# A change to a kernel

A Trainium2 kernel in raw Bass. Each change is traced through the code before it is run; then its result is given, and at the end why.

## The inputs

From the reference program:

~~~python
kernel_name = 'mk_rec_standalone_d1_rec_6c5955'
_drawn_inputs = setup_inputs
def setup_inputs(seed: int = 0):
    np.random.seed(seed)
    _w = jnp.asarray
    def _rec_inputs():
        import jax
        import jax.numpy as jnp
        _rk = jax.random.key(seed)
        r_x = -0.000611745 + 1.00059 * jax.random.normal(jax.random.fold_in(_rk, 1), (1024, 39, 16), jnp.float32)
        return r_x
    r_x = _rec_inputs()
    def _L0_rec_setup():
        import jax, jax.numpy as jnp
        import numpy as np
        F0 = 39
        CIN_SIZES = [128, 128, 128]
        B, D = (4096, 16)
        def _cin_forward(x, weights, biases):
            x0 = x
            xk = x
            fields = [F0] + CIN_SIZES
            outs = []
            for idx, s in enumerate(CIN_SIZES):
                fk = fields[idx]
                w = weights[idx].reshape(F0, fk, s)
                out = jnp.einsum('bid,bjd,ijs->bsd', x0, xk, w) + biases[idx][None, :, None]
                outs.append(out)
                xk = out
            res = jnp.concatenate(outs[1:], axis=1)
            return jnp.sum(res, axis=-1)
        key = jax.random.key(seed)
        ks = jax.random.split(key, 7)
        fields = [F0] + CIN_SIZES
        inp = {'x': jax.random.normal(ks[0], (B, F0, D), dtype=jnp.float32)}
        for i, s in enumerate(CIN_SIZES):
            m = fields[i] * F0
            inp[f'w{i}'] = jax.random.normal(ks[1 + 2 * i], (m, s), dtype=jnp.float32) * (2.0 / (m + s)) ** 0.5
            inp[f'b{i}'] = jax.random.normal(ks[2 + 2 * i], (s,), dtype=jnp.float32) * 0.02
        return inp
    _L0_rec_all = _L0_rec_setup()
    _L0_rec_in = {k: v for k, v in _L0_rec_all.items() if k in ('w0', 'b0', 'w1', 'b1', 'w2', 'b2', )}
    del _L0_rec_all
    return {
        "r_x": r_x,
        "L0_rec_w0": _L0_rec_in["w0"],
        "L0_rec_b0": _L0_rec_in["b0"],
        "L0_rec_w1": _L0_rec_in["w1"],
        "L0_rec_b1": _L0_rec_in["b1"],
        "L0_rec_w2": _L0_rec_in["w2"],
        "L0_rec_b2": _L0_rec_in["b2"],
    }
def setup_inputs(seed=0):
    import zlib
    import numpy as np
    out = dict(_drawn_inputs(seed))
    spreads = {}
    factors = {'L0_rec_b0': 3.951}
    for name, (base, spread) in spreads.items():
        noise = np.random.default_rng([zlib.crc32(name.encode()), seed]).standard_normal(out[name].shape)
        drawn = base * np.exp(spread * noise) if base else spread * noise
        out[name] = jnp.asarray(drawn.astype(out[name].dtype))
    for name, factor in factors.items():
        out[name] = (out[name] * factor).astype(out[name].dtype)
    return out
~~~

## The kernel

This version passes the check below.

~~~python
import concourse.bass as bass
from concourse import mybir
from contextlib import ExitStack
B, F, D, S = 1024, 39, 16, 128
N = B * D
CH = 512
NCH = N // CH
HB = 512
REP = 128 // F
R3 = REP * F
SHIFTS = (F + 1) // 2
EXTRA = 128 - R3
NT = SHIFTS // REP
FORMS = NT // 2
NZ = NT + 1
REST = 2 * (F - FORMS * EXTRA)
RH, RL = 32, 64
RK = RL + REST
NB = N // 128
BPC = CH // 128
GB = 128 // D
FX = F + 1
BATCHES = (40, 40, 40, 8)
ENDS = [sum(BATCHES[:k + 1]) for k in range(len(BATCHES))]
YB = max(BATCHES) * GB
W1P = 4
TAIL = BATCHES[-1] * GB
FIRST = ((0, 1), (1, 2), (2, BPC))
STAGES = [(0, 128 * a, 128 * e) for a, e in FIRST] + [(c, 0, CH) for c in range(1, NCH)]
LEAD = len(FIRST) - 1
NQ = -(-F // 4)
ACT_GROUPS = (1, 3, 6, 8)
RING = 6
ZR = 3
POOL_OPS = 6
SLOTS = BPC * NQ
def fields_of(q):
    return range(4 * q, min(4 * q + 4, F))
def act_groups(b):
    return ACT_GROUPS if b < NB - 1 else ACT_GROUPS[:-1]
def dve_fields(b):
    return [i for q in range(NQ) if q not in act_groups(b) for i in fields_of(q) if i]
ND = len(dve_fields(0))
DVE_AHEAD = {35: 0, 37: 1}
DVE_PAIRS = {5: 2, 7: 3, 14: 4, 17: 5}
PE_PAIRS = {5: 0, 10: 1, 15: 2, 19: 3, 25: 4, 29: 5, 30: NT}
ACT_FORMS = {1: 1, 11: 2, 24: 0}
PE_G = 1
PE_LAYER2 = {14 + n: range(5 * n, min(5 * n + 5, F)) for n in range(8)}
DVE_FIRST = {7: ((1, 0), (1, 1), (1, 2)), 9: ((1, 3), (1, 4), (1, 5), (1, 6))}
PE_FIRST = {8: ((1, 0), (1, 1), (1, 2)), 9: ((1, 3), (1, 4), (1, 5), (1, 6))}
DVE_FIRST.update({11 + t: ((2, t),) for t in range(NZ)})
PE_FIRST.update({12 + t: ((2, t),) for t in range(NZ)})
DVE_FIRST.update({25 + t: ((3, t),) for t in range(NT)})
PE_FIRST.update({27 + t: ((3, t),) for t in range(NZ)})
ACT_REST = (27, 2)
FINE = (0, 1, 2, 3, 4, 5)
ACT_FINE = {39: 0, 2: 1, 9: 2, 12: 3, 18: 4, 21: 5}
DVE_FINE = {0: 0, 4: 1, 10: 2, 15: 3, 20: 4, 24: 5}
SPLIT_FIRST = {10: 1, 19: 2}
ACT_O0 = 3 * NQ + 3
DVE_O0 = 3 * NQ + 5
ACT_Y2 = 22
ACT_WEIGHTS = {0: (3,), 1: (4, 5, 6), 2: (7,), 3: (8, 9)}
DVE_WEIGHTS = {2: 6, 5: 9}
ACT_SUM = 5
ACT_COPY = 3
ACT_X = (22, 12)
STARTS = {c * BPC + a // 128: st for st, (c, a, e) in enumerate(STAGES)}
def made(st, t):
    return min(st, LEAD + 1) * NZ + max(st - LEAD - 1, 0) * NT + t + 1
def fine(st, t):
    return t in FINE and st >= LEAD + 2
def fined(st, t):
    return (st - LEAD - 2) * len(FINE) + FINE.index(t) + 1
def fine_before(st, t):
    k = FINE.index(t)
    return (st, FINE[k - 2]) if k >= 2 else (st - 1, FINE[k - 2])
def used(st, t):
    return st * NZ + t + 1
def lent(st, t):
    return 3 * (st - LEAD - 2) + t // 2 + 1
def batch_of(b):
    k = next(k for k, end in enumerate(ENDS) if b < end)
    return k, b - (ENDS[k] - BATCHES[k])
def w1_part(q):
    return slice(W1P * q, min(W1P * q + W1P, F))
NW = -(-F // W1P)
def macs(g):
    b, q = divmod(g, NQ)
    return b * ND + len([i for i in dve_fields(b) if i < 4 * q + 4])
def taken(g):
    b, q = divmod(g, NQ)
    return b * len(ACT_GROUPS) + len([a for a in act_groups(b) if a <= q])
def turns():
    for b in range(NB):
        for q in range(NQ):
            yield "p", b * NQ + q, b
            if q == PE_G and b >= 2:
                yield "g", b - 2, b
    yield "g", NB - 2, NB - 1
    yield "g", NB - 1, NB - 1
def ring():
    bank, user, last, turn = {}, {}, {}, 0
    for what, n, b in turns():
        if turn == RING - 1 and any(end <= b < end + 3 for end in ENDS):
            turn = 0
        bank[what, n] = turn
        user[what, n] = last.get(turn)
        last[turn] = (what, n, b)
        turn = (turn + 1) % RING
    return bank, user
BANK, USER = ring()
LENT = [[(what, n, b) for what, n, b in turns() if b < end and BANK[what, n] == RING - 1][-1] for end in ENDS]
def cin_kernel(nc: bass.Bass, xp, xq, xr, xt, w0, b0, w1, b1, w2, b2, out, tail):
    f32, f32r = mybir.dt.float32, mybir.dt.float32r
    ALU, ACT = mybir.AluOpType, mybir.ActivationFunctionType
    ctx = ExitStack()
    with ctx:
        def sb(name, shape, dt=f32):
            return ctx.enter_context(nc.sbuf_tensor(name, shape, dt))
        def sem(name):
            return ctx.enter_context(nc.semaphore(name))
        w1h = sb("w1h", [128, F, S], f32r)
        w1l = sb("w1l", [128, F, S], f32r)
        w2s = sb("w2s", [128, F, S])
        w0s = sb("w0s", [128, NZ, S])
        w0r = sb("w0r", [RK, S], f32r)
        bias = sb("bias", [128, 3])
        b2x = sb("b2x", [128, 1])
        b1row = sb("b1row", [128, S])
        b2row = sb("b2row", [TAIL, S])
        xn = sb("xn", [128, 2, BPC, F])
        xd = sb("xd", [128, 2, 2, BPC, GB, FX], f32r)
        xe = sb("xe", [128, 2, 2, BPC, FX], f32r)
        xa = sb("xa", [128, FORMS, CH])
        xs = sb("xs", [128, NT, CH])
        xb = sb("xb", [RK, CH])
        z = sb("z", [128, ZR, CH])
        zfh = sb("zfh", [128, 2, CH], f32r)
        zfl = sb("zfl", [128, 2, CH], f32r)
        w0fh = sb("w0fh", [128, len(FINE), S], f32r)
        w0fl = sb("w0fl", [128, len(FINE), S], f32r)
        zr = sb("zr", [RK, CH], f32r)
        o0h = sb("o0h", [128, 2, CH], f32r)
        o0l = sb("o0l", [128, 2, CH], f32r)
        tm = sb("tm", [128, len(ACT_GROUPS), HB])
        su = sb("su", [128, HB])
        t0 = sb("t0", [128, S])
        hs = sb("hs", [128, 2, S])
        acc = sb("acc", [128, 2, 2, S])
        o1t = sb("o1t", [128, S])
        o1h = sb("o1h", [128, S], f32r)
        o1l = sb("o1l", [128, S], f32r)
        gs = sb("gs", [128, FX, YB])
        y2 = sb("y2", [128, YB])
        y2t = sb("y2t", [TAIL, S])
        y2e = sb("y2e", [TAIL, S])
        w1raw = gs[:, 0:F, 0:S]
        xb0, zb0 = gs[0:REST, 0:BPC, YB - S:YB], gs[0:REST, BPC:2 * BPC, YB - S:YB]
        w0b = tm[:, 0:2, :].rearrange("p a b -> p (a b)")[:, 0:NZ * S].rearrange("p (t s) -> p t s", t=NZ)
        p_p = [ctx.enter_context(nc.psum_tensor(f"p{k}", [128, HB], f32)) for k in range(RING)]
        xa_p = ctx.enter_context(nc.psum_tensor("xa_p", [128, CH], f32))
        o0_p = ctx.enter_context(nc.psum_tensor("o0_p", [128, CH], f32))
        y2_p = p_p[RING - 1]
        w1_in = [sem(f"w1_in{q}") for q in range(NW)]
        w2_in, w0_in, bias_in, b1_in, b2_in = sem("w2_in"), [sem(f"w0_in{k}") for k in range(2)], sem("bias_in"), sem("b1_in"), sem("b2_in")
        tail_ready, last_ready, odd_ready = sem("tail_ready"), sem("last_ready"), sem("odd_ready")
        xn_in = [sem(f"xn_in{k}") for k in range(2)]
        xa_in = [sem(f"xa_in{k}") for k in range(FORMS)]
        ahead_in = sem("ahead_in")
        xa_ready = sem("xa_ready")
        rest_in = [sem(f"rest_in{k}") for k in range(LEAD + 1)]
        first_in = [sem(f"first_in{k}") for k in range(LEAD + 1)]
        xd_in = [sem(f"xd_in{k}") for k in range(2)]
        xs_in, xb_in = [sem(f"xs_in{t}") for t in range(NT)], sem("xb_in")
        w0h_ready, w0r_ready = sem("w0h_ready"), sem("w0r_ready")
        zfh_ready, zfl_ready, w0f_ready = sem("zfh_ready"), sem("zfl_ready"), sem("w0f_ready")
        zh_ready, zr_ready = sem("zh_ready"), sem("zr_ready")
        xd_set, xh_ready, xl_ready = sem("xd_set"), sem("xh_ready"), sem("xl_ready")
        o1h_ready, o1l_ready = sem("o1h_ready"), sem("o1l_ready")
        w0_ready, w1h_ready, b2_ready = sem("w0_ready"), sem("w1h_ready"), sem("b2_ready")
        w1l_ready = [sem(f"w1l_ready{q}") for q in range(NW)]
        z_ready, z_used = sem("z_ready"), sem("z_used")
        o0h_ready, o0l_ready = sem("o0h_ready"), sem("o0l_ready")
        p_ready, mac_done, t_ready, pool_done = sem("p_ready"), sem("mac_done"), sem("t_ready"), sem("pool_done")
        t0_ready = sem("t0_ready")
        g_summed, g_ready = sem("g_summed"), sem("g_ready")
        y2_summed, y2_ready = sem("y2_summed"), sem("y2_ready")
        y1_stored, y2_stored = sem("y1_stored"), sem("y2_stored")
        def low_weights(eng, q):
            eng.wait_ge(w1h_ready, q + 1)
            at = w1_part(q)
            eng.tensor_tensor(w1l[:, at, :], w1raw[:, at, :], w1h[:, at, :].bitcast(f32), ALU.subtract)\
               .then_inc(w1l_ready[q], 1)
        block = ctx.enter_context(nc.Block())
        @block.sync
        def _(sp):
            def load_pairs(st):
                c, a, e = STAGES[st]
                cols = slice(c * CH + a, c * CH + e)
                if c == 0:
                    k = 0 if st else 1
                    if st == 0:
                        sp.dma_start(xa[:, 0:1, a:e], xq[:, 0:1, cols]).then_inc(ahead_in, 16)
                        sp.dma_start(xs[:, 0:2, a:e], xp[:, 0:2, cols]).then_inc(ahead_in, 16)
                    sp.dma_start(xa[:, k:FORMS, a:e], xq[:, k:FORMS, cols]).then_inc(first_in[st], 16)
                    sp.dma_start(xs[:, 2 * k:NT, a:e], xp[:, 2 * k:NT, cols]).then_inc(first_in[st], 16)
                    sp.dma_start(xb0[:, a // S:e // S, :],
                                 xr[0:REST, cols].rearrange("p (k s) -> p k s", s=S)).then_inc(rest_in[st], 16)
                    return
                if c >= 2:
                    sp.wait_ge(zr_ready, c - 1)
                sp.dma_start(xb[:, :], xr[:, cols]).then_inc(xb_in, 16)
                for t in range(NT):
                    k = t // 2
                    sp.wait_ge(z_ready, made(st - 1, 2 * k + 1))
                    if t % 2 == 0:
                        sp.dma_start(xa[:, k, :], xq[:, k, cols]).then_inc(xa_in[k], 16)
                    sp.dma_start(xs[:, t, :], xp[:, t, cols]).then_inc(xs_in[t], 16)
            def load_rows(c):
                if c >= 2:
                    sp.wait_ge(mac_done, macs((c - 1) * BPC * NQ - 1))
                    sp.wait_ge(t_ready, taken((c - 1) * BPC * NQ - 1))
                    sp.wait_ge(xl_ready, c - 1)
                sp.dma_start(xn[:, c % 2, :, :], xt[:, c * BPC:(c + 1) * BPC, :]).then_inc(xn_in[c % 2], 16)
            def load_diagonal(c):
                if c == 0:
                    sp.wait_ge(xd_set, 3)
                if c >= 2:
                    sp.wait_ge(g_summed, (c - 1) * BPC)
                sp.wait_ge(xl_ready, c + 1)
                for b in range(GB):
                    sp.dma_start(xd[D * b:D * b + D, c % 2, :, :, b, :].bitcast(f32),
                                 xe[D * b:D * b + D, c % 2, :, :, :].bitcast(f32)).then_inc(xd_in[c % 2], 16)
            def store_y1(k):
                at, n = (ENDS[k] - BATCHES[k]) * GB, BATCHES[k] * GB
                sp.wait_ge(g_ready, ENDS[k])
                sp.dma_start(out[0:S, at:at + n], gs[:, F, 0:n]).then_inc(y1_stored, 16)
            def store_y2(k):
                at, n = (ENDS[k] - BATCHES[k]) * GB, BATCHES[k] * GB
                sp.wait_ge(y2_ready, k + 1)
                sp.dma_start(out[S:2 * S, at:at + n], y2[:, 0:n]).then_inc(y2_stored, 16)
            load_pairs(0)
            for q in range(NW):
                at = w1_part(q)
                sp.dma_start(w1raw[:, at, :], w1[:, at, :]).then_inc(w1_in[q], 16)
            load_pairs(1)
            load_pairs(2)
            sp.dma_start(b2row[:, :], b2.rearrange("(a s) -> a s", a=1).broadcast_to([TAIL, S])).then_inc(b2_in, 16)
            load_rows(1)
            load_diagonal(0)
            load_pairs(LEAD + 1)
            load_pairs(LEAD + 2)
            load_diagonal(1)
            for c in range(2, NCH):
                load_rows(c)
                if (c - 1) * BPC in ENDS:
                    store_y1(ENDS.index((c - 1) * BPC))
                if c + 1 < NCH:
                    load_pairs(LEAD + c + 1)
                load_diagonal(c)
                if c == 4:
                    sp.dma_start(w2s[:, :, :], w2[:, :, :]).then_inc(w2_in, 16)
                for k, end in enumerate(ENDS):
                    if c - 2 == end // BPC:
                        store_y2(k)
            store_y2(len(ENDS) - 2)
            store_y1(len(ENDS) - 1)
            sp.wait_ge(tail_ready, 1)
            sp.dma_start(tail[:, :], y2t[:, :]).then_inc(y2_stored, 16)
            sp.wait_ge(y1_stored, len(ENDS) * 16)
            sp.wait_ge(y2_stored, len(ENDS) * 16)
        @block.gpsimd
        def _(pool):
            pool.memset(xe[:, :, 0, :, F:FX].bitcast(f32), 1.0).then_inc(xd_set, 1)
            pool.memset(xe[:, :, 1, :, F:FX].bitcast(f32), 0.0).then_inc(xd_set, 1)
            pool.memset(xd[:, :, :, :, :, :].bitcast(f32), 0.0).then_inc(xd_set, 1)
            for q in (1, 3, 5, 7, 8):
                low_weights(pool, q)
            def low_rest(c, sums):
                pool.wait_ge(zh_ready, 2 * c)
                pool.wait_ge(pool_done, sums)
                pool.tensor_tensor(zr[RL:RK, :], xb[RL:RK, :], zr[RL:RK, :].bitcast(f32), ALU.subtract)\
                    .then_inc(zr_ready, 1)
                pool.wait_ge(zr_ready, c)
            def low_sum(b):
                pool.wait_ge(o1h_ready, b + 1)
                pool.wait_ge(pool_done, (b + 1) * POOL_OPS + 1)
                if b:
                    pool.wait_ge(g_summed, b)
                pool.tensor_tensor(o1l[:, :], o1t[:, :], o1h[:, :].bitcast(f32), ALU.subtract).then_inc(o1l_ready, 1)
                pool.wait_ge(o1l_ready, b + 1)
            def low_x(c, sums):
                pool.wait_ge(xh_ready, c + 1)
                pool.wait_ge(pool_done, sums)
                pool.tensor_tensor(xe[:, c % 2, 1, :, 0:F], xn[:, c % 2, :, :],
                                   xe[:, c % 2, 0, :, 0:F].bitcast(f32), ALU.subtract).then_inc(xl_ready, 1)
                pool.wait_ge(xl_ready, c + 1)
            for b in range(NB):
                n = b * POOL_OPS
                pool.wait_ge(t_ready, 4 * b + 2)
                pool.tensor_tensor(su[:, :], tm[:, 0, :], tm[:, 1, :], ALU.add).then_inc(pool_done, 1)
                if b:
                    low_sum(b - 1)
                if b == 0 or b == 3:
                    low_x(b // 3, n + 1)
                elif b % BPC == 1 and 0 < b // BPC < NCH - 1:
                    low_x(b // BPC + 1, n + 1)
                if b % BPC == 0 and 0 < b // BPC < NCH - 1:
                    low_rest(b // BPC + 1, n + 1)
                for k in range(2, len(act_groups(b))):
                    pool.wait_ge(t_ready, 4 * b + k + 1)
                    pool.wait_ge(pool_done, n + k - 1)
                    pool.tensor_tensor(su[:, :], su[:, :], tm[:, k, :], ALU.add).then_inc(pool_done, 1)
                if b == 2:
                    low_rest(1, n + 3)
                n += len(act_groups(b)) - 4
                pool.wait_ge(pool_done, n + 3)
                pool.tensor_tensor(hs[:, :, :].rearrange("p a s -> p (a s)"), su[:, 0:2 * S], su[:, 2 * S:4 * S],
                                   ALU.add).then_inc(pool_done, 1)
                if b == NB - 1:
                    break
                pool.wait_ge(pool_done, n + 4)
                pool.wait_ge(mac_done, (b + 1) * ND)
                pool.tensor_tensor(hs[:, :, :], hs[:, :, :], acc[:, b % 2, :, :], ALU.add).then_inc(pool_done, 1)
                pool.wait_ge(pool_done, n + 5)
                pool.tensor_tensor(o1t[:, :], hs[:, 0, :], hs[:, 1, :], ALU.add).then_inc(pool_done, 1)
        @block.scalar
        def _(act):
            for part, at in enumerate((slice(0, 2), slice(2, NZ))):
                for k, dst in enumerate((w0s, w0b)):
                    act.dma_start(dst[:, at, :], w0[k][:, at, :]).then_inc(w0_in[part], 16)
            with nc.allow_non_contiguous_dma(reason="short bias columns"):
                for k, b in ((0, b0), (2, b2)):
                    act.dma_start(bias[:, k:k + 1], b.rearrange("(s a) -> s a", a=1)).then_inc(bias_in, 16)
            act.dma_start(xn[:, 0, :, :], xt[:, 0:BPC, :]).then_inc(xn_in[0], 16)
            act.dma_start(b1row[:, :], b1.rearrange("(a s) -> a s", a=1).broadcast_to([128, S])).then_inc(b1_in, 16)
            def high_weights(q):
                act.wait_ge(w1_in[q], 16)
                act.activation(w1h[:, w1_part(q), :], w1raw[:, w1_part(q), :], ACT.Copy).then_inc(w1h_ready, 1)
            def split_o0(st):
                c, a, e = STAGES[st]
                act.wait_ge(z_used, used(st, NT))
                act.activation(o0h[:, c % 2, a:e], o0_p[:, a:e], ACT.Identity, bias=bias[:, 0:1]).then_inc(o0h_ready, 1)
            def high_rest(c):
                st = LEAD + c
                act.wait_ge(xb_in, 16 * c)
                act.wait_ge(z_used, used(st - 1, NT))
                act.activation(zr[:, :], xb[:, :], ACT.Square).then_inc(zh_ready, 1)
                act.wait_ge(zh_ready, 2 * c - 1)
                act.activation(xb[RL:RK, :], xb[RL:RK, :], ACT.Square).then_inc(zh_ready, 1)
            def copy_form(st, k):
                c = st - LEAD
                act.wait_ge(xa_in[k], 16 * c)
                if c > 2 or k:
                    act.wait_ge(z_ready, made(st, 2 * k - 1) if k else made(st - 1, NT - 1))
                act.activation(xa_p[:, :], xa[:, k, :], ACT.Copy).then_inc(xa_ready, 1)
            def high_pairs(st, t):
                n = fined(st, t)
                act.wait_ge(z_ready, made(st, t))
                if n > 2:
                    act.wait_ge(z_used, used(*fine_before(st, t)))
                act.activation(zfh[:, n % 2, :], z[:, (st * NT + t) % ZR, :], ACT.Copy).then_inc(zfh_ready, 1)
            def scale_first(b):
                g = b * NQ
                act.wait_ge(p_ready, g + 1)
                if b:
                    act.wait_ge(mac_done, (b - 1) * ND + 2)
                act.activation(t0[:, :], p_p[BANK["p", g]][:, 0:S], ACT.Copy, scale=xn[:, b // BPC % 2, b % BPC, 0:1])\
                   .then_inc(t0_ready, 1)
            def scale_group(b, q):
                g, k = b * NQ + q, ACT_GROUPS.index(q)
                if b:
                    act.wait_ge(pool_done, (b - 1) * POOL_OPS + max(k, 1))
                elif k == 0:
                    act.wait_ge(w0_ready, 3)
                act.wait_ge(p_ready, g + 1)
                for j, i in enumerate(fields_of(q)):
                    mul = act.activation(tm[:, k, S * j:S * j + S], p_p[BANK["p", g]][:, S * j:S * j + S], ACT.Copy,
                                         scale=xn[:, b // BPC % 2, b % BPC, i:i + 1])
                mul.then_inc(t_ready, 1)
            def high_sum(b):
                act.wait_ge(pool_done, (b + 1) * POOL_OPS)
                if b:
                    act.wait_ge(g_summed, b)
                    act.wait_ge(o1l_ready, b)
                act.activation(o1h[:, :], o1t[:, :], ACT.Copy).then_inc(o1h_ready, 1)
            def high_x(c):
                act.wait_ge(xn_in[c % 2], (c // 2 + 1) * 16)
                if c >= 2:
                    act.wait_ge(xd_in[c % 2], c // 2 * 16 * GB)
                act.activation(xe[:, c % 2, 0, :, 0:F], xn[:, c % 2, :, :], ACT.Copy).then_inc(xh_ready, 1)
            def copy_g(b):
                k, n = batch_of(b)
                if k and n == 0:
                    act.wait_ge(y1_stored, k * 16)
                act.wait_ge(g_summed, b + 1)
                at = n * GB
                act.activation(gs[:, :, at:at + GB], p_p[BANK["g", b]][:, 0:GB * FX].rearrange("p (b f) -> p f b", b=GB),
                               ACT.Copy).then_inc(g_ready, 1)
            def finish_y2(k):
                act.wait_ge(y2_summed, k + 1)
                if k == 0:
                    act.wait_ge(b2_ready, 1)
                else:
                    act.wait_ge(y2_stored, k * 16)
                n = BATCHES[k] * GB
                act.activation(y2[:, 0:n], y2_p[:, 0:n], ACT.Identity, bias=b2x[:, 0:1]).then_inc(y2_ready, 1)
            for q in range(3):
                high_weights(q)
            act.wait_ge(bias_in, 32)
            split_o0(0)
            for c in range(NCH):
                act.wait_ge(xn_in[c % 2], (c // 2 + 1) * 16)
                for slot in range(SLOTS):
                    b, q = c * BPC + slot // NQ, slot % NQ
                    if slot == ACT_Y2 and c * BPC in ENDS:
                        finish_y2(ENDS.index(c * BPC))
                    if c == 0 and slot in SPLIT_FIRST:
                        split_o0(SPLIT_FIRST[slot])
                    if c == 0 and slot in ACT_WEIGHTS:
                        for k in ACT_WEIGHTS[slot]:
                            high_weights(k)
                    if c == 0 and slot == 5:
                        act.wait_ge(w0_ready, 3)
                        act.activation(w0r[:, :], w0s[0:RK, NT, :], ACT.Copy).then_inc(w0h_ready, 1)
                        for k, t in enumerate(FINE):
                            act.activation(w0fh[:, k, :], w0s[:, t, :], ACT.Copy).then_inc(w0h_ready, 1)
                    ahead = LEAD + c + 1 + (slot >= 3 * NQ)
                    if slot in ACT_FINE and LEAD + 1 < ahead <= LEAD + NCH - 1:
                        high_pairs(ahead, ACT_FINE[slot])
                    if slot in ACT_FORMS or c == 0 and slot == 34:
                        k = ACT_FORMS.get(slot, 0) if c else 0
                        form = LEAD + c + 1 + (k == 0)
                        if (c or slot == 34) and LEAD + 1 < form < LEAD + NCH:
                            copy_form(form, k)
                    if slot == ACT_REST[c > 0] and c + 1 < NCH:
                        high_rest(c + 1)
                    if q == ACT_COPY and b >= 2:
                        if b == 2:
                            for k in range(NW):
                                act.wait_ge(w1l_ready[k], 1)
                        copy_g(b - 2)
                    if q == ACT_SUM and b:
                        high_sum(b - 1)
                    if slot == 5 and c == 0:
                        high_x(0)
                    if slot == ACT_X[c > 0] and c + 1 < NCH:
                        high_x(c + 1)
                    if q == 0:
                        scale_first(b)
                    if q in act_groups(b):
                        scale_group(b, q)
                    if slot == ACT_O0 and c + 1 < NCH:
                        split_o0(LEAD + c + 1)
            copy_g(NB - 2)
            copy_g(NB - 1)
            act.wait_ge(y2_summed, len(ENDS))
            act.activation(y2e[:, :], y2_p[TAIL:2 * TAIL, 0:S], ACT.Copy).then_inc(odd_ready, 1)
        @block.vector
        def _(dve):
            def make_pairs(st, t):
                v = st * NT + t
                c, a, e = STAGES[st]
                if st == 0 and t == 0:
                    dve.wait_ge(ahead_in, 32)
                if c == 0 and t == (0 if st else 2):
                    dve.wait_ge(first_in[st], 32)
                if t == NT:
                    dve.wait_ge(rest_in[st], 16)
                    at = slice(a // S, e // S)
                    dve.tensor_tensor(zb0[:, at, :], xb0[:, at, :], xb0[:, at, :], ALU.mult).then_inc(z_ready, 1)
                    return
                if c:
                    dve.wait_ge(xs_in[t], 16 * c)
                if c == 1 and t % 2 == 0:
                    dve.wait_ge(xa_in[t // 2], 16 * c)
                elif c and t % 2 == 0:
                    dve.wait_ge(xa_ready, lent(st, t))
                if v >= ZR:
                    user = divmod(v - ZR, NT)
                    if fine(*user):
                        dve.wait_ge(zfl_ready, fined(*user))
                    else:
                        dve.wait_ge(z_used, used(*user))
                of = xa[:, t // 2, a:e] if c < 2 else xa_p[:, :]
                dve.tensor_tensor(z[:, v % ZR, 0:e - a], of, xs[:, t, a:e], ALU.mult)\
                   .then_inc(z_ready, 1)
            def split_low(st):
                c, a, e = STAGES[st]
                dve.wait_ge(o0h_ready, st + 1)
                dve.scalar_tensor_tensor(out=o0l[:, c % 2, a:e], in0=o0_p[:, a:e], scalar=bias[:, 0:1],
                                         in1=o0h[:, c % 2, a:e].bitcast(f32), op0=ALU.add, op1=ALU.subtract)\
                   .then_inc(o0l_ready, 1)
            def low_pairs(st, t):
                n = fined(st, t)
                dve.wait_ge(zfh_ready, n)
                if n > 2:
                    dve.wait_ge(z_used, used(*fine_before(st, t)))
                dve.tensor_tensor(zfl[:, n % 2, :], z[:, (st * NT + t) % ZR, :], zfh[:, n % 2, :].bitcast(f32), ALU.subtract)\
                   .then_inc(zfl_ready, 1)
            def mac_group(b, q):
                g = b * NQ + q
                dve.wait_ge(p_ready, g + 1)
                for j, i in enumerate(fields_of(q)):
                    if i == 0:
                        continue
                    n = dve_fields(b).index(i)
                    src, dst = p_p[BANK["p", g]][:, S * j:S * j + S], acc[:, b % 2, n % 2, :]
                    if n == 0 and b >= 2:
                        dve.wait_ge(pool_done, (b - 2) * POOL_OPS + 5)
                    if n == 0:
                        dve.wait_ge(t0_ready, b + 1)
                    if n >= 2:
                        dve.wait_ge(mac_done, b * ND + n - 1)
                    dve.scalar_tensor_tensor(out=dst, in0=src, scalar=xn[:, b // BPC % 2, b % BPC, i:i + 1],
                                             in1=dst if n >= 2 else t0[:, :] if n else b1row[:, :],
                                             op0=ALU.mult, op1=ALU.add).then_inc(mac_done, 1)
            dve.wait_ge(w0_in[0], 32)
            def pair_weights(a, e):
                dve.tensor_tensor(w0s[:, a:e, :], w0s[:, a:e, :], w0b[:, a:e, :], ALU.add).then_inc(w0_ready, 1)
            pair_weights(0, 2)
            make_pairs(0, 0)
            make_pairs(0, 1)
            dve.wait_ge(w0_in[1], 32)
            pair_weights(2, 4)
            make_pairs(0, 2)
            pair_weights(4, NZ)
            for t in range(3, NZ):
                make_pairs(0, t)
            low_weights(dve, 0)
            dve.wait_ge(bias_in, 32)
            split_low(0)
            for q in (2, 4):
                low_weights(dve, q)
            dve.tensor_scalar(b2x[:, :], bias[:, 2:3], float(D), None, ALU.mult).then_inc(b2_ready, 1)
            dve.wait_ge(b1_in, 16)
            for c in range(NCH):
                dve.wait_ge(xn_in[c % 2], (c // 2 + 1) * 16)
                for slot in range(SLOTS):
                    if c == 0:
                        if slot == 13:
                            dve.wait_ge(w0h_ready, 1 + len(FINE))
                            for k, t in enumerate(FINE):
                                dve.tensor_tensor(w0fl[:, k, :], w0s[:, t, :], w0fh[:, k, :].bitcast(f32), ALU.subtract)\
                                   .then_inc(w0f_ready, 1)
                            dve.tensor_tensor(w0r[RH:RH + REST, :], w0s[RH:RH + REST, NT, :],
                                              w0r[RH:RH + REST, :].bitcast(f32), ALU.subtract).then_inc(w0r_ready, 1)
                        if slot in DVE_WEIGHTS:
                            low_weights(dve, DVE_WEIGHTS[slot])
                        for st, t in DVE_FIRST.get(slot, ()):
                            make_pairs(st, t)
                        if slot in SPLIT_FIRST:
                            split_low(SPLIT_FIRST[slot])
                    elif slot in DVE_PAIRS and c + 1 < NCH:
                        make_pairs(LEAD + c + 1, DVE_PAIRS[slot])
                    if slot in DVE_AHEAD and c + 2 < NCH:
                        make_pairs(LEAD + c + 2, DVE_AHEAD[slot])
                    if c and slot in DVE_FINE and c + 1 < NCH:
                        low_pairs(LEAD + c + 1, DVE_FINE[slot])
                    if slot == DVE_O0 and c + 1 < NCH:
                        split_low(LEAD + c + 1)
                    b, q = c * BPC + slot // NQ, slot % NQ
                    if q not in act_groups(b):
                        mac_group(b, q)
            dve.wait_ge(pool_done, (NB - 1) * POOL_OPS + 3)
            dve.wait_ge(mac_done, (NB - 1) * ND + len(dve_fields(NB - 1)))
            dve.tensor_tensor(hs[:, :, :], hs[:, :, :], acc[:, (NB - 1) % 2, :, :], ALU.add).then_inc(last_ready, 1)
            dve.wait_ge(last_ready, 1)
            dve.wait_ge(o1l_ready, NB - 1)
            dve.wait_ge(g_summed, NB - 1)
            dve.tensor_tensor(o1h[:, :], hs[:, 0, :], hs[:, 1, :], ALU.add).then_inc(o1h_ready, 1)
            dve.tensor_tensor(o1t[:, :], hs[:, 0, :], hs[:, 1, :], ALU.add).then_inc(last_ready, 1)
            dve.wait_ge(last_ready, 2)
            dve.wait_ge(o1h_ready, NB)
            dve.tensor_tensor(o1l[:, :], o1t[:, :], o1h[:, :].bitcast(f32), ALU.subtract).then_inc(o1l_ready, 1)
            dve.wait_ge(b2_in, 16)
            dve.wait_ge(y2_summed, len(ENDS))
            dve.scalar_tensor_tensor(out=y2t[:, :], in0=b2row[:, :], scalar=float(D), in1=y2_p[0:TAIL, 0:S],
                                     op0=ALU.mult, op1=ALU.add).then_inc(last_ready, 1)
            dve.wait_ge(last_ready, 3)
            dve.wait_ge(odd_ready, 1)
            dve.tensor_tensor(y2t[:, :], y2t[:, :], y2e[:, :], ALU.add).then_inc(tail_ready, 1)
        @block.tensor
        def _(pe):
            def layer0(st, t):
                v = st * NT + t
                c, a, e = STAGES[st]
                if t == NT and c:
                    pe.wait_ge(zr_ready, c)
                    if c == 1:
                        pe.wait_ge(w0r_ready, 1)
                    pe.matmul(o0_p[:, a:e], w0r[:, :], zr[:, a:e], start=False, stop=True).then_inc(z_used, 1)
                    return
                if fine(st, t):
                    k, n = FINE.index(t), fined(st, t) % 2
                    pe.wait_ge(zfl_ready, fined(st, t))
                    if fined(st, t) == 1:
                        pe.wait_ge(w0f_ready, len(FINE))
                    if t == 0:
                        pe.wait_ge(o0l_ready, st)
                    pe.matmul(o0_p[:, a:e], w0fh[:, k, :], zfh[:, n, a:e], start=(t == 0), stop=False)
                    pe.matmul(o0_p[:, a:e], w0fl[:, k, :], zfh[:, n, a:e], start=False, stop=False)
                    pe.matmul(o0_p[:, a:e], w0fh[:, k, :], zfl[:, n, a:e], start=False, stop=False).then_inc(z_used, 1)
                    return
                pe.wait_ge(z_ready, made(st, t))
                if t == 0 and st:
                    pe.wait_ge(o0l_ready, st)
                at, rows = (w0s[:, t, :], z[:, v % ZR, 0:e - a]) if t < NT else (w0s[0:REST, t, :], zb0[:, a // S:e // S, :])
                to = o0_p[:, a:e] if t < NT else o0_p[:, a:e].rearrange("p (k s) -> p k s", s=S)
                pe.matmul(to, at, rows, start=(t == 0), stop=(t == NT)).then_inc(z_used, 1)
            def consumed(what, n, b):
                if what == "g":
                    pe.wait_ge(g_ready, n + 1)
                elif n % NQ in act_groups(b):
                    pe.wait_ge(t_ready, taken(n))
                else:
                    pe.wait_ge(mac_done, macs(n))
            def place(what, n, b):
                if USER[what, n] is not None:
                    consumed(*USER[what, n])
                    k = len([end for end in ENDS if end <= b])
                    if BANK[what, n] == RING - 1 and k and USER[what, n][2] < ENDS[k - 1]:
                        pe.wait_ge(y2_ready, k)
                return p_p[BANK[what, n]]
            def group(b, q):
                g, c = b * NQ + q, b // BPC
                if b < 1:
                    pe.wait_ge(w1h_ready, fields_of(q)[-1] // W1P + 1)
                    pe.wait_ge(w1l_ready[fields_of(q)[-1] // W1P], 1)
                if q == 0 and b in STARTS:
                    pe.wait_ge(o0h_ready, STARTS[b] + 1)
                    pe.wait_ge(o0l_ready, STARTS[b] + 1)
                cols = slice(b % BPC * 128, b % BPC * 128 + 128)
                high, low = o0h[:, c % 2, cols], o0l[:, c % 2, cols]
                fs = slice(fields_of(q)[0], fields_of(q)[-1] + 1)
                dst = place("p", g, b)[:, 0:S * len(fields_of(q))]
                wh, wl = (w[:, fs, :].rearrange("p i s -> p (i s)") for w in (w1h, w1l))
                pe.matmul(dst, high, wh, start=True, stop=False)
                pe.matmul(dst, high, wl, start=False, stop=False)
                pe.matmul(dst, low, wh, start=False, stop=True).then_inc(p_ready, 1)
            def g_sum(b):
                c, k = b // BPC, b % BPC
                pe.wait_ge(o1l_ready, b + 1)
                if k == 0:
                    pe.wait_ge(xd_in[c % 2], (c // 2 + 1) * 16 * GB)
                xh, xl = (xd[:, c % 2, a, k, :, :].rearrange("p b f -> p (b f)") for a in range(2))
                dst = place("g", b, min(b + 2, NB - 1))[:, 0:GB * FX]
                pe.matmul(dst, o1h[:, :], xh, start=True, stop=False)
                pe.matmul(dst, o1h[:, :], xl, start=False, stop=False)
                pe.matmul(dst, o1l[:, :], xh, start=False, stop=True).then_inc(g_summed, 1)
            def layer2(k, fields):
                n = BATCHES[k] * GB
                if fields[0] == 0:
                    pe.wait_ge(g_ready, ENDS[k])
                    consumed(*LENT[k])
                    if k == 0:
                        pe.wait_ge(w2_in, 16)
                    else:
                        pe.wait_ge(y2_ready, k)
                for i in fields:
                    mm = pe.matmul(y2_p[:, 0:n], w2s[:, i, :], gs[:, i, 0:n], start=(i == 0), stop=(i == F - 1))
                if fields[-1] == F - 1:
                    mm.then_inc(y2_summed, 1)
            for t in range(NZ):
                pe.wait_ge(w0_ready, 1 if t < 2 else 2 if t < 4 else 3)
                layer0(0, t)
            for c in range(NCH):
                for slot in range(SLOTS):
                    b, q = c * BPC + slot // NQ, slot % NQ
                    if c * BPC in ENDS and slot in PE_LAYER2:
                        layer2(ENDS.index(c * BPC), PE_LAYER2[slot])
                    if c and slot in PE_PAIRS and c + 1 < NCH:
                        layer0(LEAD + c + 1, PE_PAIRS[slot])
                    group(b, q)
                    if c == 0:
                        for st, t in PE_FIRST.get(slot, ()):
                            layer0(st, t)
                    if q == PE_G and b >= 2:
                        g_sum(b - 2)
                    if b == NB - 1 and q == NQ - 1:
                        g_sum(b - 1)
            g_sum(NB - 1)
            pe.wait_ge(g_ready, NB)
            consumed(*LENT[-1])
            pe.wait_ge(y2_ready, len(ENDS) - 1)
            for i in range(F):
                at = i % 2 * TAIL
                mm = pe.matmul(y2_p[at:at + TAIL, 0:S], gs[:, i, 0:TAIL], w2s[:, i, :], start=(i < 2), stop=(i >= F - 2))
            mm.then_inc(y2_summed, 1)
def kernel(**inputs):
    import numpy as np
    import concourse.bacc as bacc
    from concourse.bass_utils import run_bass_kernel_spmd
    x = np.asarray(inputs["r_x"])
    by_field = np.ascontiguousarray(x.transpose(1, 0, 2).reshape(F, N))
    first, second = np.zeros((128, NZ), int), np.zeros((128, NZ), int)
    held = np.ones((128, NZ), bool)
    held[:, NT] = False
    f = np.arange(F)
    for t in range(NT):
        for k in range(REP):
            first[F * k:F * k + F, t], second[F * k:F * k + F, t] = f, (f + REP * t + k + 1) % F
        g = t // 2 * EXTRA + np.arange(EXTRA)
        apart = np.where(np.isin((g + SHIFTS) % F, np.arange(FORMS * EXTRA, F)), SHIFTS, 0)
        first[R3:, t], second[R3:, t] = g, (g + (apart if t % 2 else REP * NT + 1)) % F
    g = np.arange(FORMS * EXTRA, F)
    g = np.concatenate([g, (g - SHIFTS) % F])
    for at in (0, RH, RL):
        first[at:at + REST, NT] = second[at:at + REST, NT] = g
        held[at:at + REST, NT] = True
    rest = np.zeros((RK, N), np.float32)
    rest[held[:RK, NT]] = by_field[first[:RK, NT][held[:RK, NT]]]
    arrays = {
        "xp": np.ascontiguousarray(by_field[second[:, :NT]]),
        "xq": np.ascontiguousarray(by_field[first[:, 0:NT:2]]),
        "xr": rest,
        "xt": np.ascontiguousarray(x.transpose(0, 2, 1).reshape(NB, 128, F).transpose(1, 0, 2)),
    }
    w = np.asarray(inputs["L0_rec_w0"]).reshape(F, F, S)
    pairs = np.zeros((2, 128, NZ, S), np.float32)
    pairs[0][held] = w[first, second][held]
    apart = held & (first != second)
    pairs[1][apart] = w[second, first][apart]
    arrays["w0"] = pairs
    arrays["b0"] = np.ascontiguousarray(inputs["L0_rec_b0"])
    for k in (1, 2):
        arrays[f"w{k}"] = np.ascontiguousarray(
            np.asarray(inputs[f"L0_rec_w{k}"]).reshape(F, 128, S).transpose(1, 0, 2))
        arrays[f"b{k}"] = np.ascontiguousarray(inputs[f"L0_rec_b{k}"])
    nc = bacc.Bacc("TRN2", target_bir_lowering=False, num_devices=1)
    ap = {n: nc.dram_tensor(n, a.shape, mybir.dt.float32, kind="ExternalInput").ap() for n, a in arrays.items()}
    out = nc.dram_tensor("out", (2 * S, B), mybir.dt.float32, kind="ExternalOutput").ap()
    tail = nc.dram_tensor("tail", (TAIL, S), mybir.dt.float32, kind="ExternalOutput").ap()
    cin_kernel(nc, ap["xp"], ap["xq"], ap["xr"], ap["xt"], ap["w0"], ap["b0"], ap["w1"], ap["b1"], ap["w2"], ap["b2"], out, tail)
    got = run_bass_kernel_spmd(nc, [arrays], core_ids=[0]).results[0]
    result = np.array(got["out"].T)
    result[B - TAIL:, S:] = got["tail"]
    return result
~~~

## The check

Each version is built for the chip and then run in the instruction-level simulator with its race detector on. The run must end, and the outputs must be finite and agree with the reference within bounds. A version can fail by a data race, a semaphore race, a deadlock, NaN or inf, wrong values, a read of memory that it has not written, or a refusal by the build. The simulator fills memory that was never written with NaN and refuses most reads of bytes that still belong to an earlier tile.

## Change 1, to the kernel above

~~~diff
--- before.py
+++ after.py
@@ -41,31 +41,32 @@
 def dve_fields(b):
     return [i for q in range(NQ) if q not in act_groups(b) for i in fields_of(q) if i]
 ND = len(dve_fields(0))
-DVE_AHEAD = {35: 0, 37: 1}
-DVE_PAIRS = {5: 2, 7: 3, 14: 4, 17: 5}
-PE_PAIRS = {5: 0, 10: 1, 15: 2, 19: 3, 25: 4, 29: 5, 30: NT}
-ACT_FORMS = {1: 1, 11: 2, 24: 0}
+DVE_AHEAD = ({37: 0, 38: 1}, {27: 0, 31: 1})
+DVE_PAIRS = {4: 2, 6: 3, 15: 4, 18: 5}
+PE_PAIRS = {4: 0, 7: 1, 15: 2, 18: 3, 26: 4, 30: 5, 31: NT}
+ACT_FORMS = ({34: (1, 0), 39: (1, 1)}, {11: (0, 2), 24: (1, 0), 36: (1, 1)})
 PE_G = 1
-PE_LAYER2 = {14 + n: range(5 * n, min(5 * n + 5, F)) for n in range(8)}
-DVE_FIRST = {7: ((1, 0), (1, 1), (1, 2)), 9: ((1, 3), (1, 4), (1, 5), (1, 6))}
-PE_FIRST = {8: ((1, 0), (1, 1), (1, 2)), 9: ((1, 3), (1, 4), (1, 5), (1, 6))}
-DVE_FIRST.update({11 + t: ((2, t),) for t in range(NZ)})
-PE_FIRST.update({12 + t: ((2, t),) for t in range(NZ)})
-DVE_FIRST.update({25 + t: ((3, t),) for t in range(NT)})
+PE_LAYER2 = {16 + n: range(5 * n, min(5 * n + 5, F)) for n in range(8)}
+DVE_FIRST = {5: tuple((1, t) for t in range(NZ)), 10: ((2, 0), (2, 1)), 11: ((2, 2),), 13: ((2, 3), (2, 4)),
+             14: ((2, 5), (2, 6))}
+PE_FIRST = {9: tuple((1, t) for t in range(NZ)), 12: ((2, 0), (2, 1)), 13: ((2, 2),), 14: ((2, 3),), 15: ((2, 4),),
+            16: ((2, 5), (2, 6))}
+DVE_FIRST.update({24 + t: ((3, t),) for t in range(NT)})
 PE_FIRST.update({27 + t: ((3, t),) for t in range(NZ)})
-ACT_REST = (27, 2)
+ACT_REST = (27, 16)
 FINE = (0, 1, 2, 3, 4, 5)
-ACT_FINE = {39: 0, 2: 1, 9: 2, 12: 3, 18: 4, 21: 5}
-DVE_FINE = {0: 0, 4: 1, 10: 2, 15: 3, 20: 4, 24: 5}
-SPLIT_FIRST = {10: 1, 19: 2}
+ACT_FINE = ({38: 0, 39: 1}, {7: 2, 9: 3, 18: 4, 22: 5, 30: 0, 37: 1})
+DVE_FINE = ({39: 0}, {2: 1, 10: 2, 13: 3, 21: 4, 25: 5, 33: 0})
+SPLIT_FIRST = {10: 1, 18: 2}
+ACT_W0, DVE_W0 = 22, 33
 ACT_O0 = 3 * NQ + 3
 DVE_O0 = 3 * NQ + 5
-ACT_Y2 = 22
+ACT_Y2 = 26
 ACT_WEIGHTS = {0: (3,), 1: (4, 5, 6), 2: (7,), 3: (8, 9)}
 DVE_WEIGHTS = {2: 6, 5: 9}
 ACT_SUM = 5
 ACT_COPY = 3
-ACT_X = (22, 12)
+ACT_X = (22, 25)
 STARTS = {c * BPC + a // 128: st for st, (c, a, e) in enumerate(STAGES)}
 def made(st, t):
     return min(st, LEAD + 1) * NZ + max(st - LEAD - 1, 0) * NT + t + 1
@@ -305,9 +306,9 @@
                     low_sum(b - 1)
                 if b == 0 or b == 3:
                     low_x(b // 3, n + 1)
-                elif b % BPC == 1 and 0 < b // BPC < NCH - 1:
+                elif b % BPC == 3 and 0 < b // BPC < NCH - 1:
                     low_x(b // BPC + 1, n + 1)
-                if b % BPC == 0 and 0 < b // BPC < NCH - 1:
+                if b % BPC == 2 and 0 < b // BPC < NCH - 1:
                     low_rest(b // BPC + 1, n + 1)
                 for k in range(2, len(act_groups(b))):
                     pool.wait_ge(t_ready, 4 * b + k + 1)
@@ -422,19 +423,20 @@
                     if c == 0 and slot in ACT_WEIGHTS:
                         for k in ACT_WEIGHTS[slot]:
                             high_weights(k)
-                    if c == 0 and slot == 5:
+                    if c == 0 and slot == ACT_W0:
                         act.wait_ge(w0_ready, 3)
                         act.activation(w0r[:, :], w0s[0:RK, NT, :], ACT.Copy).then_inc(w0h_ready, 1)
                         for k, t in enumerate(FINE):
                             act.activation(w0fh[:, k, :], w0s[:, t, :], ACT.Copy).then_inc(w0h_ready, 1)
-                    ahead = LEAD + c + 1 + (slot >= 3 * NQ)
-                    if slot in ACT_FINE and LEAD + 1 < ahead <= LEAD + NCH - 1:
-                        high_pairs(ahead, ACT_FINE[slot])
-                    if slot in ACT_FORMS or c == 0 and slot == 34:
-                        k = ACT_FORMS.get(slot, 0) if c else 0
-                        form = LEAD + c + 1 + (k == 0)
-                        if (c or slot == 34) and LEAD + 1 < form < LEAD + NCH:
-                            copy_form(form, k)
+                    if slot in ACT_FINE[c > 0]:
+                        t = ACT_FINE[c > 0][slot]
+                        ahead = c + 1 + (t < 2)
+                        if ahead < NCH:
+                            high_pairs(LEAD + ahead, t)
+                    if slot in ACT_FORMS[c > 0]:
+                        ahead, k = ACT_FORMS[c > 0][slot]
+                        if c + 1 + ahead < NCH:
+                            copy_form(LEAD + c + 1 + ahead, k)
                     if slot == ACT_REST[c > 0] and c + 1 < NCH:
                         high_rest(c + 1)
                     if q == ACT_COPY and b >= 2:
@@ -540,7 +542,7 @@
                 dve.wait_ge(xn_in[c % 2], (c // 2 + 1) * 16)
                 for slot in range(SLOTS):
                     if c == 0:
-                        if slot == 13:
+                        if slot == DVE_W0:
                             dve.wait_ge(w0h_ready, 1 + len(FINE))
                             for k, t in enumerate(FINE):
                                 dve.tensor_tensor(w0fl[:, k, :], w0s[:, t, :], w0fh[:, k, :].bitcast(f32), ALU.subtract)\
@@ -555,10 +557,13 @@
                             split_low(SPLIT_FIRST[slot])
                     elif slot in DVE_PAIRS and c + 1 < NCH:
                         make_pairs(LEAD + c + 1, DVE_PAIRS[slot])
-                    if slot in DVE_AHEAD and c + 2 < NCH:
-                        make_pairs(LEAD + c + 2, DVE_AHEAD[slot])
-                    if c and slot in DVE_FINE and c + 1 < NCH:
-                        low_pairs(LEAD + c + 1, DVE_FINE[slot])
+                    if slot in DVE_AHEAD[c > 0] and c + 2 < NCH:
+                        make_pairs(LEAD + c + 2, DVE_AHEAD[c > 0][slot])
+                    if slot in DVE_FINE[c > 0]:
+                        t = DVE_FINE[c > 0][slot]
+                        ahead = c + 1 + (t < 1)
+                        if ahead < NCH:
+                            low_pairs(LEAD + ahead, t)
                     if slot == DVE_O0 and c + 1 < NCH:
                         split_low(LEAD + c + 1)
                     b, q = c * BPC + slot // NQ, slot % NQ
@@ -642,13 +647,18 @@
                 pe.matmul(dst, low, wh, start=False, stop=True).then_inc(p_ready, 1)
             def g_sum(b):
                 c, k = b // BPC, b % BPC
-                pe.wait_ge(o1l_ready, b + 1)
+                if b < NB - 1:
+                    pe.wait_ge(o1l_ready, b + 1)
+                else:
+                    pe.wait_ge(o1h_ready, NB)
                 if k == 0:
                     pe.wait_ge(xd_in[c % 2], (c // 2 + 1) * 16 * GB)
                 xh, xl = (xd[:, c % 2, a, k, :, :].rearrange("p b f -> p (b f)") for a in range(2))
                 dst = place("g", b, min(b + 2, NB - 1))[:, 0:GB * FX]
                 pe.matmul(dst, o1h[:, :], xh, start=True, stop=False)
                 pe.matmul(dst, o1h[:, :], xl, start=False, stop=False)
+                if b == NB - 1:
+                    pe.wait_ge(o1l_ready, NB)
                 pe.matmul(dst, o1l[:, :], xh, start=False, stop=True).then_inc(g_summed, 1)
             def layer2(k, fields):
                 n = BATCHES[k] * GB
~~~

### Trace

1. The diff, hunk by hunk.
 - Tables: `DVE_AHEAD`, `DVE_PAIRS`, `PE_PAIRS`, `ACT_FORMS`, `ACT_FINE`, `DVE_FINE`, `DVE_FIRST`, `PE_FIRST`, `PE_LAYER2` and `SPLIT_FIRST` move work among the 40 slots of a chunk. Among others, they touch z, zfh, zfl, xa_p, o0_p, z_ready, z_used, xa_ready, zfh_ready and zfl_ready.
 - `ACT_W0`, `DVE_W0`, `ACT_Y2`, `ACT_X` and `ACT_REST` move the w0r/w0fh copies, w0fl, the y2 finish, high_x and high_rest.
 - Pool: low_x moves from `b % BPC == 1` to 3; low_rest from `b % BPC == 0` to 2.
 - Scalar and vector loops: table lookups by `c > 0`.
 - g_sum: the last block waits on o1h_ready first and on o1l_ready before the third matmul.

2. Constants: NT = 6, NZ = 7, LEAD = 2, NQ = 10, SLOTS = 40, NCH = 32. Stage st ≥ 3 is chunk st-2. made(3,5) = 27, made(4,t) = 28+t.

3. Does the vector engine jam at slot 5, where all of stage 1 is made? (1,3) has v = 9 and needs z_used for (1,0), which PE issues after group 9. Groups 6 to 9 reuse banks 0 to 3, last used by groups 0 to 3: vector slots 0 and 2, scalar slots 1 and 3. Group 9 needs w1l part 9; `low_weights(dve, DVE_WEIGHTS[slot])` precedes make_pairs in slot 5. All are available, so PE reaches (1,0) and the chain runs.

4. Stage 2. (2,0) to (2,2), at slots 10 and 11, have users (1,3) to (1,5), issued by PE in slot 9. (2,3) and (2,4), at slot 13, need (2,0) and (2,1) from PE slot 12. (2,5) at slot 14 needs (2,2) from PE slot 13, whose group 13 reuses the bank of group 7 (vector slot 7). PE finishes stage 2 at slot 16 and the split at slot 18 waits for z_used 21. Closed.

5. w0r and w0fh at scalar slot 22, w0fl and w0r's second part at vector slot 33. The first reader is layer0(3,6) at PE slot 33, which waits `w0r_ready`; fine stage 4 waits `w0f_ready` 6. The writers precede the readers.

6. Stage 4 ahead, in chunk 0. Scalar slot 34, copy_form(4,0), waits xa_in[0] ≥ 32. SP issues that DMA after zr_ready ≥ 1, given by Pool's low_rest(1) at b = 2. That needs high_rest(1) at scalar slot 27 and block 2's third scalar group at slot 26, both before 34. Vector makes (4,0) and (4,1) at slots 37 and 38, with users (3,3) and (3,4) from PE slots 30 and 31. Scalar slot 39 waits made(4,1) = 29 before rewriting xa_p. Chunk 0 completes.

7. Chunk 1 up to slot 23. Vector slot 4, (4,2), waits xa_ready 2, given at scalar slot 39 of chunk 0. Scalar slot 7 high_pairs(4,2) waits z_used for (4,0), PE slot 4; slot 9 waits for (4,1), PE slot 7. Scalar slot 11 copy_form(4,2) waits made(4,3), vector slot 6. Slot 16 high_rest(2) needs xb_in 32 and z_used(3,6); both come. Slot 18 needs PE slot 15, slot 22 needs PE slot 18 and vector slot 18. All run.

8. Scalar slot 24 of chunk 1: `ACT_FORMS[1][24] = (1, 0)`, and 1+1+1 < 32, so copy_form(5,0) is issued for chunk 3. It opens with `act.wait_ge(xa_in[k], 16 * c)`, xa_in[0] ≥ 48. Chunk 0 used first_in and ahead_in, so chunks 1 and 2 give 32, and the missing 16 come only from chunk 3's load.

9. Who issues that load? SP, in its loop's c = 2: load_rows(2), then load_pairs(5). The latter has chunk 3 and starts with `sp.wait_ge(zr_ready, c - 1)`, zr_ready ≥ 2, before xb and xa. zr_ready is incremented only in low_rest, once per chunk, so low_rest(2) is needed.

10. When does Pool issue low_rest(2)? The new condition is `b % BPC == 2` with b//4+1 = 2, so b = 6. Pool's order for b = 6 is: wait t_ready 26, first su sum, `low_sum(b - 1)`, then low_rest(2, n+1). low_sum(5) opens with `pool.wait_ge(o1h_ready, b + 1)`, o1h_ready ≥ 6.

11. Who gives the sixth o1h_ready? Scalar `if q == ACT_SUM and b: high_sum(b - 1)` with ACT_SUM = 5, so high_sum(5) is at b = 6, q = 5, which is slot 25. Slot 24 is b = 6, q = 4. Could another writer help? The vector engine increments o1h_ready only in the epilogue. Could Pool pass its wait? Its instructions are in program order and its wait blocks the later ones; the Trainium skill calls ScalarE's, VectorE's and GpSimd's queues strict FIFO.

12. The ring is therefore closed: scalar slot 24 waits xa_in[0] 48; SP waits zr_ready 2; Pool waits o1h_ready 6 before low_rest(2); o1h_ready 6 stands behind scalar slot 24. In the old code low_rest(2) stood at b = 4, after high_sum(3) at scalar slot 5, well ahead of 24. The count of t_ready 26 (scalar slot 23) does get met, so Pool reaches exactly the o1h wait.

13. The remaining places, briefly. low_x(2) at b = 7 with high_x(2) at scalar slot 25 lies behind the stuck slot and is never reached. The g_sum change: the third matmul alone reads o1l, behind `pe.wait_ge(o1l_ready, NB)`, and the first two read o1h behind o1h_ready 128; ordered. PE_LAYER2 starts at 16 and ACT_Y2 at 26, after its last slot 23. No operand or buffer changes shape, so no refusal or space question arises.

14. Is a race met before the stop? The z, zfh and xa_p rewrites through chunk 1 slot 24 each carry a wait reached in steps 3 to 7, and none is unordered. The ring in step 12 depends on no timing and is met at the first steady chunk. The forecast is a hang in chunk 1, with scalar, SP and Pool waiting on one another and PE and vector starving behind them.

Verdict before the run: it deadlocks (chance of passing: 3 in 100).

### Result

The version deadlocked.

~~~text
DeadlockException: Deadlock detected!
simulate(): machine quiescent with 13 timeline(s) still parked — deadlock:
  Core 0: SP waits for PL, PL waits for ACT, ACT waits for SP.
  Core 0: SP is stuck at I-132 (DMACopy, kernel.py:215): zr_ready (Sem147) is 1 and must be >= 2. PL I-1209 (TensorTensor, kernel.py:285) would add 1, but comes 3 instructions after I-1204, where PL is stuck; 29 more instructions would add to it.
  Core 0: PL is stuck at I-1204 (EventSemaphore, just before kernel.py:293): o1h_ready (Sem151) is 5 and must be >= 6. ACT I-4176 (Activation, kernel.py:389) would add 1, but comes 3 instructions after I-4171, where ACT is stuck; 122 more instructions would add to it.
  Core 0: ACT is stuck at I-4171 (EventSemaphore, just before kernel.py:359): xa_in0 (Sem121) is 32 and must be >= 48. SP I-134 (DMACopy, kernel.py:220) would add 16, but comes 1 instruction after I-132, where SP is stuck; 28 more instructions would add to it.
  Core 0: DVE is stuck at I-9772 (EventSemaphore, just before kernel.py:490): xs_in0 (Sem134) is 32 and must be >= 48. SP I-135 (DMACopy, kernel.py:221) would add 16, but comes 2 instructions after I-132, where SP is stuck; 28 more instructions would add to it.
~~~

## Trying a fix

Step 12's ring: ACT (xa_in0 32 of 48), SP (zr_ready 1 of 2), PL (o1h_ready 5 of 6). Moving low_rest to `b % BPC == 1` frees zr_ready before slot 24. Separately, copy_g at slot 23 needs y2_summed: layer2 now reads gs through slots 22 and 23.

~~~diff
--- before.py
+++ after.py
@@ -309,5 +309,5 @@
                 elif b % BPC == 3 and 0 < b // BPC < NCH - 1:
                     low_x(b // BPC + 1, n + 1)
-                if b % BPC == 2 and 0 < b // BPC < NCH - 1:
+                if b % BPC == 1 and 0 < b // BPC < NCH - 1:
                     low_rest(b // BPC + 1, n + 1)
                 for k in range(2, len(act_groups(b))):
@@ -397,4 +397,5 @@
                 if k and n == 0:
                     act.wait_ge(y1_stored, k * 16)
+                    act.wait_ge(y2_summed, k)
                 act.wait_ge(g_summed, b + 1)
                 at = n * GB
~~~

At b = 5, low_rest(2) needs only o1h_ready 5 from slot 15 and zh_ready 4 from slot 16, so the load precedes scalar slot 24. The batch's first copy_g now follows layer2's last read of gs. The new wait at scalar slot 23 depends on PE slot 23, before its group, whose earlier banks are already released. The remaining risk is a later race or deadlock that the early stop hid; the traced counts show none. Chance of passing: 88 in 100.

The patched version passed the check.

The run confirms that both hunks together pass; the patched version was not run on a chip. The ring is cured. `low_rest` now stands one block earlier than the change put it and one block later than in the kernel before it, and each later batch's first `copy_g` now waits for layer2's last matmul; ending `PE_LAYER2` by slot 21 would also order that copy. The y2_summed hunk was not tested alone. "needs only" is false: Pool also waits t_ready 22 and g_summed 4.

## Why change 1 failed

The rule is the code's own: each engine's block runs in program order; the Trainium skill (TensorE page) calls ScalarE and GpSimd queues strict FIFO. Before, `low_rest(2)` ran at block 4, needing nothing from ACT later than `high_sum(3)` at slot 5. Separately, reads of gs need an edge to its rewrite: layer2 ended at slot 21, ahead of the g_sum whose count `copy_g` waits for. A chip would hang too, though none was run.

The trace in hindsight. The forecast was right, by the true cause. Steps 8 to 12 decided it. Step 6 is false where it says `low_rest(1)` needs "block 2's third scalar group at slot 26": the call follows the loop over k = 2 and 3, whose last wait is t_ready 12, the fourth group, at slot 28. That is still before slot 34, so the conclusion holds. Step 13 compares `PE_LAYER2` with `ACT_Y2` alone and leaves out `copy_g` at slot 23, which rewrites gs. The deadlocked run stopped before the first such copy, at block 42, so it neither shows nor excludes that race. The result settles that chunk 0 completes. The reordered last g_sum was not reached in that run; the patched version has the same lines and passed.

To carry over. When a table or a block condition moves work to a later slot, follow every wait that the moved increment feeds, through the order of each engine's list, including unrelated waits that share a queue with it, such as the xb guard placed ahead of the xa loads here. Follow moved reads too, up to the next write of their buffer.
